# A change to a kernel

A Trainium2 kernel in raw Bass. Each change is traced through the code before it is run; then its result is given, and at the end why.

## The inputs

From the reference program:

~~~python
kernel_name = 'mk_decoder_preln_d1_seqx_r4_23ee3c'
~~~

The reference program's inputs, by name, type and shape:

~~~text
x: float32 [4, 512, 512]
ctx_512: float32 [4, 512, 128]
L0_attn_weight_qkv: float32 [3072, 512]
L0_attn_weight_proj: float32 [512, 2048]
L0_ffn_gate_w: float32 [8, 512]
L0_ffn_w1: float32 [8, 352, 512]
L0_ffn_w2: float32 [8, 352, 512]
L0_ffn_w3: float32 [8, 512, 352]
L0_ffn_sw1: float32 [704, 512]
L0_ffn_sw2: float32 [704, 512]
L0_ffn_sw3: float32 [512, 704]
~~~

## The kernel

This version passes the check below. Parts that the changes do not touch are left out, as marked.

~~~python
from collections import namedtuple
from contextlib import ExitStack
import concourse.bass as bass
from concourse import mybir
P = 128
ALU = mybir.AluOpType
ACT = mybir.ActivationFunctionType
AX_X = mybir.AxisListType.X
F32 = mybir.dt.float32
F32R = mybir.dt.float32r
BF16 = mybir.dt.bfloat16
BATCH, SEQ, HID = 4, 512, 512
TOK_TILES = SEQ // P
TILES = BATCH * TOK_TILES
KC = HID // P
GROUPS, QPG, D = 4, 4, 128
# ... lines 17 to 19 left out
ATT_SCALE = float(D) ** -0.5
# ... lines 21 to 24 left out
class Count:
    def __init__(self, sem, start=0):
        self.sem, self.start, self.n = sem, start, 0
    def mark(self, ins):
        ins.then_inc(self.sem, 1)
        self.n += 1
        return self.start + self.n
    def seal(self, eng, ins):
        eng.wait_ge(self.sem, self.mark(ins))
# ... lines 34 to 43 left out
S_FIRST = 28
# ... lines 45 to 47 left out
for at, us in ((6, (0, 1)), (7, (2, 3)), (8, (4, 5)), (10, (10, 11)), (11, (12, 13)), (12, (14, 15)), (18, (24, 25)),
               (19, (26, 27))):
    START_END[3, at] = [("first_s", u) for u in us]
for at, us in ((9, (6, 7)), (13, (16, 17)), (17, (20, 21))):
# ... lines 52 to 112 left out
def products(pe, dst, pairs):
    for n, (lhs, rhs) in enumerate(pairs):
        last = pe.matmul(dst, lhs, rhs, start=(n == 0), stop=(n == len(pairs) - 1))
    return last
# ... lines 117 to 140 left out
KV, XG, XD = 8, 4, 16
# ... lines 142 to 146 left out
S_UNITS = XG * TOK_TILES
VW = 32
# ... lines 149 to 158 left out
def cross_steps(m):
    ops = []
    for k in range(8):
        at = S_FIRST + S_UNITS * m + 2 * k
# ... lines 163 to 172 left out
X_TURNS = FIRST_TURNS + [op[1:] for item in range(ITEMS + 2) for op in cross_steps(item) if op[0] == "t"]
# ... lines 174 to 181 left out
EXPERTS, WIDE, SHARED = 8, 352, 704
# ... lines 183 to 188 left out
TOP = 2
N_ROUTED = (TOP * BATCH * SEQ - EXPERTS) // P + EXPERTS
N_SMALL = EXPERTS + 1
N_BIG = (N_ROUTED - N_SMALL) // 2
assert 2 * N_BIG + N_SMALL == N_ROUTED
# ... lines 194 to 199 stand in the diff
TAIL_TILES = 5
HEAD_TILES = TILES - TAIL_TILES
N_Y = HEAD_TILES + N_ROUTED + TAIL_TILES
RING = 3
Y_RING = 4
# ... lines 205 to 210 stand in the diff
    for t in range(HEAD_TILES):
        steps += [Step(t, n, t, n == 0, n == 1) for n in range(2)]
    x = HEAD_TILES
    for s in range(N_SLOT):
        for _ in range(2 if COLUMN[s] < N_BIG else 1):
# ... lines 216 to 220 left out
FFN = ffn_steps()
N_FFN = len(FFN)
N_LOAD = 2 + N_SLOT + 2
LOAD_FIRST = [min(i for i, s in enumerate(FFN) if s.load == n) for n in range(N_LOAD)]
LOAD_LAST = [max(i for i, s in enumerate(FFN) if s.load == n) for n in range(N_LOAD)]
X_FIRST = [min(i for i, s in enumerate(FFN) if s.x == n) for n in range(N_Y)]
X_LAST = [max(i for i, s in enumerate(FFN) if s.x == n) for n in range(N_Y)]
TAIL_AT = X_FIRST[HEAD_TILES + N_ROUTED]
def routed(n):
    return n - HEAD_TILES if HEAD_TILES <= n < HEAD_TILES + N_ROUTED else None
def tile_of(n):
    return n if n < HEAD_TILES else n - N_ROUTED
def tiles_of(s):
    return [routed(FFN[i].x) for i in range(LOAD_FIRST[2 + s], LOAD_LAST[2 + s] + 1)]
# ... lines 235 to 242 left out
TURNS = [("g", 0), ("x", 0)] + [("g", t) for t in range(1, EARLY_LOGITS)]
# ... lines 244 to 246 left out
PICK_STEP = LAST_LOGITS + 1
RANK_STEP = PICK_STEP + 2
# ... lines 249 to 253 left out
def build(nc, x, ctx_in, w_qkv_t, w_proj_t, gate_t, w1_t, w2_t, w3_t, kinds, out):
# ... lines 255 to 262 left out
    with ExitStack() as whole:
        def sem(name):
            return whole.enter_context(nc.semaphore(name))
        def keep(name, shape, dt=F32):
            return whole.enter_context(nc.sbuf_tensor(name, shape, dt))
        ps = whole.enter_context(nc.psum_tensor("ps", [P, 8, 512], F32))
# ... lines 269 to 302 left out
        s_res = sem("s_res")
        S_BANK, T_BANK, O_BANK, G_BANK = 0, 2, 4, 6
# ... lines 305 to 336 left out
        s_fn = sem("s_fn")
        s_gt = sem("s_gt")
        s_gh = sem("s_gh")
        s_ft = sem("s_ft")
        s_fh = sem("s_fh")
        s_fl = sem("s_fl")
# ... lines 343 to 356 stand in the diff
        s_b1, s_b2, s_b3 = (sem(f"s_b{n}") for n in (1, 2, 3))
        s_h1 = sem("s_h1")
        s_h2 = sem("s_h2")
        s_si = sem("s_si")
# ... lines 361 to 370 left out
        H1, H2, HT, HY, TURN, LOGIT, RANK = 0, 1, 2, 3, 5, 7, 7
        XST, XS, XO, XT = 0, 3, 6, 7
        def first_bank(u):
            return (G_BANK if u < LATE_FIRST else S_BANK) + u % 2
        pa = ExitStack()
        def sba(name, shape, dt=F32):
            return pa.enter_context(nc.sbuf_tensor(name, shape, dt))
        xh = sba("xh", [P, KC, BATCH * SEQ], F32R)
        xl = sba("xl", [P, KC, BATCH * SEQ], F32R)
# ... lines 380 to 408 left out
        def sbb(name, shape, dt=F32):
            return pb.enter_context(nc.sbuf_tensor(name, shape, dt))
# ... lines 411 to 423 left out
        k3 = sbb("k3", [P, KV, SEQ])
        q3 = sbb("q3", [P, 4, 2, SEQ])
        o_t = sbb("o_t", [P, 2, SEQ])
        xp = sbb("xp", [P, 2, XG, TOK_TILES, SEQ])
# ... lines 428 to 430 left out
        pc = ExitStack()
        def sbc(name, shape, dt=F32):
            return pc.enter_context(nc.sbuf_tensor(name, shape, dt))
        def block_of_weights(n):
            w12h, w3h = sbc(f"w12h{n}", [P, KC, 2, WIDE], F32R), sbc(f"w3h{n}", [P, WC, HID], F32R)
            with ExitStack() as come:
                w12_raw = come.enter_context(nc.sbuf_tensor(f"w12_raw{n}", [P, KC, 2, WIDE], F32))
                w3_raw = come.enter_context(nc.sbuf_tensor(f"w3_raw{n}", [P, WC, HID], F32))
            w12l, w3l = sbc(f"w12l{n}", [P, KC, 2, WIDE], F32R), sbc(f"w3l{n}", [P, WC, HID], F32R)
            return w12_raw, w3_raw, w12h, w12l, w3h, w3l
        pd = ExitStack()
        fn_all = pd.enter_context(nc.sbuf_tensor("fn_all", [P, TILES, HID], F32))
        pd.close()
        weights_2 = block_of_weights(2)
# ... lines 445 to 452 stand in the diff
        hl = sbc("hl", [P, 2, WC, P], F32R)
        logit = sbc("logit", [P, TILES, EXPERTS])
        gprob = sbc("gprob", [P, TILES, EXPERTS])
        ghit = sbc("ghit", [P, TILES, EXPERTS])
# ... lines 457 to 459 left out
        share = sbc("share", [P, TOP, TILES])
        pick = sbc("pick", [P, TOP, TILES, EXPERTS])
        chosen = sbc("chosen", [P, TILES, EXPERTS], BF16)
        place_f = sbc("place_f", [P, TOP, TILES])
        place = sbc("place", [P, TOP, TILES], mybir.dt.int32)
# ... lines 465 to 476 left out
        slot_i = sbc("slot_i", [P, N_SLOT], mybir.dt.int32)
        num_i = sbc("num_i", [P, N_BIG], mybir.dt.int32)
        number = sbc("number", [P, N_SLOT])
        back = sbc("back", [P, N_SMALL])
        rev = sbc("rev", [P, EXPERTS])
        full = sbc("full", [P, 2, THRESHOLDS])
        upto = sbc("upto", [P, EXPERTS, EXPERTS])
# ... lines 484 to 496 stand in the diff
        m_way = nc.dram_tensor("m_way", (2, 2, 2, 2, SEQ), F32).ap()
        block = whole.enter_context(nc.Block())
        @block.sync
        def _(sp):
# ... lines 501 to 506 left out
            for g in range(GROUPS - 1):
# ... lines 508 to 512 left out
            sp.wait_ge(s_q, N_QKV * GROUPS)
# ... lines 514 to 518 left out
            def to_rows(way, hi, lo, s_hi, s_lo, value, s_kept):
                low_at = 1 if hi is k_hi else 2
                sp.wait_ge(s_hi, value)
                for n in {0, 1, 2} - {low_at}:
                    sp.dma_start(way[n * XD:(n + 1) * XD].rearrange("d j n -> (d j) n"), hi[:, :]).then_inc(s_kept, 16)
                sp.wait_ge(s_lo, value)
                sp.dma_start(way[low_at * XD:(low_at + 1) * XD].rearrange("d j n -> (d j) n"), lo[:, :])\
                    .then_inc(s_kept, 16)
# ... lines 527 to 536 left out
            def take_keys(b, part):
                kvs = slice(part * KV // 2, (part + 1) * KV // 2)
                sp.wait_ge(s_xks, 48 * (b + 1))
                if b:
                    sp.wait_ge(s_st, S_UNITS * (KV * (b - 1) + kvs.stop))
# ... lines 542 to 544 left out
            def take_queries(m):
# ... lines 546 to 548 left out
                for side in range(2):
                    at = m % 2 * XG + side
                    sp.dma_start(q3[side * SLOT:side * SLOT + X_PART, m % 4, :, :],
                                 q_way[m // 2 % 2, :, at:at + 3:2, :]).then_inc(s_xq3[m % 4], 16)
# ... lines 553 to 564 left out
            for side in range(2):
                sp.dma_start(k3[side * SLOT + X_PART:side * SLOT + X_ROWS, :, :],
                             q3[0:2, 0, 0:1, :].to_broadcast([2, KV, SEQ])).then_inc(s_one, 16)
# ... lines 568 to 578 left out
            def load_piece(which, load):
                buf = load % RING
                if 2 <= load < 2 + N_SLOT:
                    col = COLUMN[load - 2]
                    block = sp.value_load(slot_i[0:1, col:col + 1], min_val=0, max_val=EXPERTS - 1)
                else:
                    block = EXPERTS + (load if load < 2 else load - 2 - N_SLOT)
                if load >= RING:
                    last = LOAD_LAST[load - RING]
                    if which < 2:
                        sp.wait_ge((s_h1, s_h2)[which], last + 1)
                    else:
                        sp.wait_ge(s_y, last + 1)
                if which < 2:
                    sp.dma_start(w12_raw[buf][:, :, which, :], (w1_v, w2_v)[which][:, :, bass.ds(block * WIDE, WIDE)])\
                        .then_inc(s_wd[which][buf], 16)
# ... lines 595 to 615 stand in the diff
                if m + 3 < ITEMS:
                    take_queries(m + 3)
                if m % KV == KV // 2 and m + KV < ITEMS:
                    take_keys(m // KV + 1, 0)
                if m % KV == 0 and m:
                    take_keys(m // KV, 1)
                for kind, n in turns_in(m, 4):
                    if kind == "q":
                        keep_queries(n)
                    else:
# ... lines 626 to 655 stand in the diff
                        load_piece(1, load)
                for load in range(RING, N_LOAD):
                    if LOAD_LAST[load - RING] == i - 2:
                        load_piece(2, load)
                for q in range(N_ROUTED):
                    if X_LAST[HEAD_TILES + q] == i - 2:
                        keep_rows(q)
            for b in range(2):
                sp.wait_ge(s_mix, TOP * TOK_TILES * (b + 1))
                sp.dma_start(out_v[b], res[:, b * TOK_TILES:(b + 1) * TOK_TILES, :]).then_inc(s_out, 16)
            for t in range(2 * TOK_TILES, TILES, 2):
                sp.wait_ge(s_yd, t + 2)
                sp.wait_ge(s_mix, TOP * (t + 2))
# ... lines 669 to 672 left out
        def _(pool):
# ... lines 674 to 679 left out
            for t in (ident, ident_b):
                pool.affine_select(out=t[:, :], in_=t[:, :], compare_op=ALU.not_equal, fill=1.0, base=0,
                                   pattern=[[-1, P]], channel_multiplier=1).then_inc(s_cst, 1)
            pool.affine_select(out=mask[:, :], in_=mask[:, :], compare_op=ALU.is_ge, fill=MASKED, base=0,
                               pattern=[[-1, P]], channel_multiplier=1).then_inc(s_cst, 1)
# ... lines 685 to 691 left out
            pool.wait_ge(s_q, N_QKV * GROUPS)
# ... lines 693 to 695 left out
            def both_parts(raw, hi, lo, s_hi, s_lo, n):
                pool.tensor_tensor(hi[:, :].bitcast(F32R), raw[:, :], one.to_broadcast([P, SEQ]), ALU.mult).then_inc(s_hi, 1)
# ... lines 698 to 714 left out
            def order_keys(b):
# ... lines 716 to 719 left out
                pool.tensor_tensor(ctx_p[:, :, :].rearrange("p t (d k) -> p t d k", d=XD),
                                   ctx_s[:, :, :].rearrange("p t (k d) -> p t d k", d=XD),
                                   one.unsqueeze(2).unsqueeze(3).to_broadcast(shape), ALU.mult).then_inc(s_cp, 1)
            def build_values(b):
                pool.wait_ge(s_ctx, 16 * b + 16)
                if b >= 2:
                    pool.wait_ge(s_xpv, KV * (b - 1))
                ctx_h = ctx_s[:, :, :].rearrange("p t (k d) -> p k t d", k=KV)
                shape = [P, TOK_TILES, XD]
                for kv in range(KV):
                    ins = pool.tensor_tensor(vx[:, b % 2, kv, :, 0:XD], ctx_h[:, kv],
                                             one.unsqueeze(2).to_broadcast(shape), ALU.mult)
                ins.then_inc(s_vx, 1)
            def split_maxima(m):
# ... lines 734 to 737 left out
                pool.tensor_tensor(xm[:, m % 2, :, 0, :].bitcast(F32R), value,
                                   one.unsqueeze(2).to_broadcast([P, 2, 2 * TOK_TILES]), ALU.mult).then_inc(s_mh, 1)
# ... lines 740 to 742 left out
            def add_result(n):
                pool.wait_ge(s_od, n + 1)
                at = n % KV * XG * XD
                dst = res[:, :, :].rearrange("p (b t) c -> p b t c", b=BATCH)[:, n // KV, :, at:at + XG * XD]
# ... lines 747 to 750 left out
            split_queries(0)
            clear_values(0)
            build_values(0)
            split_queries(1)
# ... lines 755 to 763 stand in the diff
                    power_next(b)
                if b == BATCH - 1 and 4 <= kv < 7:
                    power(kv - 4, 2 * BATCH + kv - 3)
                if m == 0:
# ... lines 768 to 779 left out
                tiles = slice(0, TOK_TILES)
                pool.wait_ge(s_var, BATCH + b + 2)
                pool.tensor_tensor(rstd[:, tiles], norm["ve"][:, tiles], half[:, :], ALU.pow).then_inc(s_pow, 1)
            for m in range(ITEMS + 2):
# ... lines 784 to 789 stand in the diff
            pool.affine_select(out=before_t[:, :], in_=ones_b[:, :], compare_op=ALU.is_gt, fill=0.0, base=0,
                               pattern=[[1, P]], channel_multiplier=-1).then_inc(s_num, 1)
            pool.tensor_copy(number[:, 0:N_BIG], num_i[:, :]).then_inc(s_num, 1)
            for i in range(N_SMALL):
                pool.memset(number[:, N_BIG + i:N_BIG + i + 1], float(N_BIG + i // 2)).then_inc(s_num, 1)
# ... lines 795 to 799 left out
            numbers = number[:, 0:EXPERTS]
            pool.tensor_scalar(rev[:, :], numbers, -1.0, float(EXPERTS), ALU.mult, ALU.add).then_inc(s_num, 1)
            pool.tensor_scalar(back[:, :], number[:, 0:N_SMALL], -1.0, float(N_SMALL - 1), ALU.mult, ALU.add)\
                .then_inc(s_num, 1)
# ... lines 804 to 816 stand in the diff
                t, r = mixed_tile(n)
                if n >= 8:
                    pool.wait_ge(s_mix, n - 7)
                pool.indirect_dma_start(mixed[:, n % 8, :], None, rows_y,
                                        bass.IndirectOffsetOnAxis(ap=place[:, r, t:t + 1], axis=0))\
                    .then_inc(s_back[n % 8], 16)
        @block.tensor
        def _(pe):
# ... lines 825 to 835 left out
            def project(piece, b, bank):
                toks = slice(b * SEQ, (b + 1) * SEQ)
                products(pe, ps[:, G_BANK + bank, :],
# ... lines 839 to 844 left out
            def scores(u):
# ... lines 846 to 848 left out
                for q, kk in ((qh, kh), (qh, kl), (ql, kh)):
                    ins = pe.matmul(ps[:, S_BANK + u % 2, 0:w], q[:, h, i * P:w], kk[:, b % 2, 0:w],
                                    start=False, stop=True, skip_group_check=True)
                ins.then_inc(s_s, 1)
# ... lines 853 to 867 left out
            def chain_taken(g, place, c):
# ... lines 869 to 871 left out
                elif before[0][0][0] == "out":
                    i, b = before[0][0][1:]
                    pe.wait_ge(s_res, TILES * g + b * TOK_TILES + i + 2)
# ... lines 875 to 878 left out
            def turn_up(kind, n):
                if kind == "k":
                    pe.wait_ge(s_cp, n + 1)
                    for i in range(TOK_TILES):
                        ins = turned(pe, ps[:, XT, i * P:(i + 1) * P],
                                     ctx_p[:, i, :], ident[:, :])
                elif kind == "q":
                    pe.wait_ge(s_xn2, TOK_TILES * (n // (KV // 2) + 1))
                    at = n % (KV // 2) * P
                    for i in range(TOK_TILES):
                        ins = turned(pe, ps[:, XT, i * P:(i + 1) * P],
                                     xn[:, i, at:at + P], ident[:, :])
                else:
                    pe.wait_ge(s_ml, n + 1)
                    ins = turned(pe, ps[0:32, XT, 0:P], xm[:, n % 2].rearrange("p s l h -> p (s l h)"), ident[:, :])
                ins.then_inc({"k": s_kt, "q": s_qt, "m": s_mt}[kind], 1)
            def score(u, bank):
                m = u // S_UNITS
                if u % S_UNITS == 0:
                    pe.wait_ge(s_xk3[m % KV // (KV // 2)], 32 * (m // KV + 1))
# ... lines 899 to 901 left out
                pe.matmul(ps[:, bank, :], q3[rows, m % 4, h // 2, i * P:(i + 1) * P].bitcast(F32R),
                          k3[rows, m % KV, :].bitcast(F32R), start=True, stop=True).then_inc(s_xs, 1)
# ... lines 904 to 913 left out
            def group(g, place):
                for op, c, t, k in walk(place):
# ... lines 916 to 931 left out
                    elif op[0] == "turn":
                        pe.wait_ge(s_pn, N_UNIT * g + op[1] + 1)
                        pe.wait_ge(s_tl, turns_done(g, t) - 1)
                        for j in range(op[1] % TOK_TILES + 1):
                            ins = turned(pe, ps[:, T_BANK + (1 + t) % 2, j * P:(j + 1) * P],
                                               probs[op[1] % 4][:, j * P:(j + 1) * P], ident[:, :])
                        ins.then_inc(s_t, 1)
# ... lines 939 to 979 left out
            pe.wait_ge(s_res, GROUPS * TILES + 1)
            def cross(m):
                for op in cross_steps(m):
                    if op[0] == "t":
                        kind, n = op[1:]
                        at = X_TURNS.index((kind, n))
                        if X_TURNS[at - 1][0] == "o":
                            pe.wait_ge(s_od, X_TURNS[at - 1][1] + 1)
                        else:
                            pe.wait_ge(s_ta, taken(*X_TURNS[at - 1]))
                        if kind != "o":
                            turn_up(kind, n)
                        else:
                            pe.wait_ge(s_oe, n + 1)
                            for i in range(TOK_TILES):
                                ins = turned(pe, ps[:, XT, i * P:(i + 1) * P], o_t[:, n % 2, i * P:(i + 1) * P],
                                             ident[:, :])
                            ins.then_inc(s_ot, 1)
# ... lines 998 to 1011 left out
                    elif op[0] == "pv":
                        j, n = op[1], m - 1
                        if j == 0:
                            pe.wait_ge(s_vx, n // KV + 1)
# ... lines 1016 to 1018 left out
                        for h in range(XG):
                            ins = pe.matmul(ps[VW * h:VW * (h + 1), XO, :], vx[:, n // KV % 2, n % KV, j, :],
                                            xp[:, n % 2, h, j, :], start=(j == 0), stop=(j == TOK_TILES - 1),
                                            tile_position=(0, VW * h))
                        if j == TOK_TILES - 1:
                            ins.then_inc(s_xpv, 1)
# ... lines 1025 to 1027 left out
            def bank_of_turn(kind, n):
                at = TURNS.index((kind, n))
# ... lines 1030 to 1033 left out
            def turn_row(bank, src):
                for c in range(KC):
                    ins = turned(pe, ps[:, bank, c * P:(c + 1) * P], src[:, c * P:(c + 1) * P], ident[:, :])
                return ins
            def turn_for_logits(t):
                pe.wait_ge(s_fn, t + 1)
                turn_row(bank_of_turn("g", t), fn_all[:, t, :]).then_inc(s_gt, 1)
            def turn_x(n):
                bank = bank_of_turn("x", n)
                if routed(n) is not None:
                    q = routed(n)
                    pe.wait_ge(s_xr[q % 4], 16 * (q // 4) + 16)
                    src = mixed[:, q % 4, :]
                elif n < HEAD_TILES:
                    src = fn_all[:, n, :]
                else:
                    pe.wait_ge(s_fn, TILES + TAIL_TILES)
                    src = fn[:, tile_of(n) - HEAD_TILES, :]
                turn_row(bank, src).then_inc(s_ft, 1)
            def logits(t):
# ... lines 1054 to 1056 left out
                for c in range(KC):
                    ins = pe.matmul(gate_ps[:, t, :], xg[:, t % 2, c, :], gate_s[:, c, :], start=(c == 0), stop=True,
                                    skip_group_check=True)
                ins.then_inc(s_lg, 1)
            def ranks():
                pe.wait_ge(s_pick, 1)
                every = chosen[:, :, :].rearrange("p t e -> p (t e)")
                pe.matmul(rank_ps[:, 0:EXPERTS * TILES], before_t[:, :], every, start=True, stop=True)
                for n in range(1, TILES + 1):
# ... lines 1066 to 1071 stand in the diff
                first = LOAD_FIRST[step.load] == i
                if X_FIRST[step.x] == i:
                    pe.wait_ge(s_fl, step.x + 1)
                for k in range(2):
                    if first:
                        pe.wait_ge((s_b1, s_b2)[k], step.load + 1)
                    if i:
                        pe.wait_ge((s_si, s_hd)[k], i)
                    products(pe, ps[:, (H1, H2)[k], 0:WIDE],
                             [(f[:, xb, c, :], w[buf][:, c, k, :])
                              for w, f in ((w12h, x_h), (w12l, x_h), (w12h, x_l)) for c in range(KC)])\
                        .then_inc((s_h1, s_h2)[k], 1)
# ... lines 1084 to 1086 left out
            def turn_hidden(i):
# ... lines 1088 to 1090 left out
                for k in range(WC):
                    n = P if k + 1 < WC else ROWS_LAST
                    ins = turned(pe, ps[0:n, HT, k * P:(k + 1) * P], hid[:, i % 2, k * P:k * P + n], ident[:, :])
                ins.then_inc(s_ht, 1)
            def results(i):
# ... lines 1096 to 1098 left out
                if LOAD_FIRST[step.load] == i:
                    pe.wait_ge(s_b3, step.load + 1)
# ... lines 1101 to 1108 left out
                for m, (lhs, rhs) in enumerate(pairs):
                    ins = pe.matmul(ps[:, HY + n % 2, :], lhs, rhs, start=(step.opens and m == 0),
                                    stop=(step.closes and m == len(pairs) - 1))
                ins.then_inc(s_y, 1)
# ... lines 1113 to 1118 left out
            for i in range(N_FFN):
# ... lines 1120 to 1125 left out
                    turn_hidden(i - 1)
                if len(logits_in(i)):
                    logits(logits_in(i)[-1])
                if i >= 2:
# ... lines 1130 to 1135 stand in the diff
        @block.scalar
        def _(act):
            act.nop().then_inc(s_exp, 1)
            act.nop().then_inc(s_te, 1)
# ... lines 1140 to 1148 left out
            def take(piece, b, bank):
                name = PROJ_ORDER[piece]
                src = ps[:, G_BANK + bank, :]
                if piece == 0:
                    ins = act.copy(kh[:, b % 2, :], src)
                elif piece == 1:
                    ins = act.copy(v_t[:, :], src)
                else:
                    ins = act.mul(qh[:, name, :], src, ATT_SCALE)
                return ins
# ... lines 1159 to 1237 left out
            def high_x(n):
                act.wait_ge(s_ft, n + 1)
# ... lines 1240 to 1243 left out
            def high_w(which, load):
                buf = load % RING
                act.wait_ge(s_wd[which][buf], 16 * (load // RING) + 16)
# ... lines 1247 to 1249 left out
                else:
                    act.copy(w3h[buf][:, :, :], w3_raw[buf][:, :, :]).then_inc(s_a3, 1)
            def silu(i):
                act.wait_ge(s_h1, i + 1)
# ... lines 1254 to 1261 left out
            def take_result(n):
# ... lines 1263 to 1266 left out
                act.copy(y_s[:, q % Y_RING, :], ps[:, HY + n % 2, :]).then_inc(s_ya, 1)
# ... lines 1268 to 1297 left out
        def _(dve):
            dve.nop().then_inc(s_res, 1)
# ... lines 1300 to 1317 left out
            def low_chain(piece, b, bank, value):
                dve.wait_ge(s_q, value)
                src = ps[:, G_BANK + bank, :]
                if piece == 0:
                    ins = dve.tensor_tensor(kl[:, b % 2, :], src, kh[:, b % 2, :].bitcast(F32), ALU.subtract)
                else:
                    h = PROJ_ORDER[piece]
                    ins = dve.scalar_tensor_tensor(ql[:, h, :], src, ATT_SCALE, qh[:, h, :].bitcast(F32), ALU.mult,
                                                   ALU.subtract)
                ins.then_inc(s_ql, 1)
# ... lines 1328 to 1371 left out
            def query(b, t):
                at = "p (a d j) -> p a j d"
                dve.tensor_scalar(xn[:, t, :].rearrange(at, d=XD, j=2 * XG),
                                  res_b[:, b, t, :].rearrange("p (a j d) -> p a j d", d=XD, j=2 * XG), mv[:, t, 0:1],
                                  rstd[:, t:t + 1], ALU.subtract, ALU.mult).then_inc(s_xn2, 1)
# ... lines 1377 to 1405 left out
            def group(g, place, base):
# ... lines 1407 to 1410 left out
                for op, c, t, k in walk(place):
                    if op[0] == "moments":
                        dve.wait_ge(s_res, TILES * g + TOK_TILES + 1)
# ... lines 1414 to 1416 left out
                    elif op[0] == "queries":
                        dve.wait_ge(s_q, N_QKV * GROUPS)
# ... lines 1419 to 1456 left out
                    elif op[0] == "out":
                        tile = op[2] % BATCH * TOK_TILES + op[1]
                        dve.wait_ge(s_g, chains_done(g, c))
                        dve.tensor_tensor(res[:, tile, :], ps[:, G_BANK + c % 2, :], res[:, tile, :], ALU.add)\
                           .then_inc(s_res, 1)
# ... lines 1462 to 1465 left out
            base = count.n
# ... lines 1467 to 1473 left out
            def norm_piece(b, kv, k):
                if b == BATCH - 1:
                    if 2 <= kv < 5 and k % 2:
                        if k == 1:
                            dve.wait_ge(s_to, KV * (kv - 1))
# ... lines 1479 to 1490 left out
                if (kv, k) in QUERY_AT:
                    t = QUERY_AT.index((kv, k))
                    if t == 0:
                        dve.wait_ge(s_qt, KV // 2 * (b + 1))
# ... lines 1495 to 1521 left out
            def normal_row(dst, t):
                normal(dst, t).then_inc(s_fn, 1)
# ... lines 1524 to 1527 left out
            def low_w(which, load):
                buf = load % RING
                dve.wait_ge((s_a1, s_a2, s_a3)[which], load + 1)
# ... lines 1531 to 1535 left out
            def gated(i):
                dve.wait_ge(s_h2, i + 1)
                dve.wait_ge(s_si, i + 1)
                dve.tensor_tensor(hid[:, i % 2, :], ps[:, H2, 0:WIDE], hid[:, i % 2, :], ALU.mult).then_inc(s_hd, 1)
# ... lines 1540 to 1543 left out
            def add_result(n):
                t = tile_of(n)
                dve.wait_ge(s_y, X_LAST[n] + 1)
                if n == N_Y - 1:
                    dve.wait_ge(s_mix, TOP * TILES)
                dve.tensor_tensor(res[:, t, :], ps[:, HY + n % 2, :], res[:, t, :], ALU.add).then_inc(s_yd, 1)
            def mix(n):
# ... lines 1551 to 1556 left out
                dve.scalar_tensor_tensor(res[:, t, :], mixed[:, n % 8, :], share[:, r, t:t + 1], res[:, t, :],
                                         ALU.mult, ALU.add).then_inc(s_mix, 1)
            def spread(t):
# ... lines 1560 to 1562 left out
            def softmax_and_picks():
                dve.wait_ge(s_lg, TILES)
                count.seal(dve, dve.tensor_reduce(gmax[:, :], gate_ps, AX_X, ALU.max))
                dve.tensor_tensor(logit[:, :, :], gate_ps, spread(gmax[:, :]), ALU.subtract).then_inc(s_lb, 1)
# ... lines 1567 to 1581 left out
            def places():
                square = [P, 2, EXPERTS, EXPERTS]
                dve.wait_ge(s_rank, 1)
                count.seal(dve, dve.tensor_copy(total[:, :], rank_ps[:, EXPERTS * TILES:]))
                count.seal(dve, dve.tensor_tensor(grid[:, :, :, :],
                                                  total[:, :].unsqueeze(1).unsqueeze(3).to_broadcast(square),
                                                  full[:, :, :].unsqueeze(2).to_broadcast(square), ALU.is_gt))
                count.seal(dve, dve.tensor_reduce(counts_e[:, :, :], grid[:, :, :, :], AX_X, ALU.add))
                count.seal(dve, dve.tensor_tensor(counts_e[:, 0, :], counts_e[:, 0, :], counts_e[:, 1, :], ALU.subtract))
                count.seal(dve, dve.tensor_tensor(grid[:, :, :, :], upto[:, :, :].unsqueeze(1).to_broadcast(square),
                                                  counts_e[:, :, :].unsqueeze(2).to_broadcast(square), ALU.mult))
                count.seal(dve, dve.tensor_reduce(ends[:, :, :], grid[:, :, :, :], AX_X, ALU.add))
                count.seal(dve, dve.tensor_tensor(begins[:, :, :], ends[:, :, :], counts_e[:, :, :], ALU.subtract))
                count.seal(dve, dve.tensor_scalar(limit[:, :], counts_e[:, 1, :], float(BIG), None, ALU.mult))
                count.seal(dve, dve.tensor_scalar(shift[:, :], begins[:, 0, :], -float(P), float((N_ROUTED - 1) * P),
                                                  ALU.mult, ALU.add))
                count.seal(dve, dve.scalar_tensor_tensor(shift[:, :], ends[:, 1, :], -float(BIG), shift[:, :],
                                                         ALU.mult, ALU.add))
                count.seal(dve, dve.tensor_scalar(total[:, :], begins[:, 1, :], float(BIG), None, ALU.mult))
                rank = rank_ps[:, 0:EXPERTS * TILES].rearrange("p (t e) -> p t e", t=TILES)
                count.seal(dve, dve.tensor_tensor(ghit[:, :, :], rank, per_tile(limit[:, :]), ALU.is_ge))
                count.seal(dve, dve.tensor_tensor(ghit[:, :, :], ghit[:, :, :], per_tile(shift[:, :]), ALU.mult))
                count.seal(dve, dve.tensor_tensor(gpos[:, :, :], rank, per_tile(total[:, :]), ALU.add))
                count.seal(dve, dve.tensor_tensor(ghit[:, :, :], ghit[:, :, :], gpos[:, :, :], ALU.add))
# ... lines 1606 to 1612 stand in the diff
                def along(t, n):
                    return t.unsqueeze(2).to_broadcast([P, n, EXPERTS])
                small = slot_f[:, N_BIG:]
                count.seal(dve, dve.tensor_tensor(grid_s[:, :, :], along(number[:, :], N_SLOT), over(ends[:, 1, :], N_SLOT),
# ... lines 1617 to 1622 left out
                count.seal(dve, dve.scalar_tensor_tensor(small, small, float(EXPERTS), free_f[:, :], ALU.subtract, ALU.mult))
# ... lines 1624 to 1626 left out
            for t in range(EARLY_LOGITS):
                normal_row(fn_all[:, t, :], t)
# ... lines 1629 to 1631 left out
            for t in logits_in(0):
                normal_row(fn_all[:, t, :], t)
            moments(dve, count, res_b[:, BATCH - 1], norm, TILES - TOK_TILES, TOK_TILES, s_var)
            low_w(2, 0)
            for i in range(N_FFN):
                ahead = FFN[i + 1].load if i + 1 < N_FFN and LOAD_FIRST[FFN[i + 1].load] == i + 1 else None
# ... lines 1638 to 1646 left out
                for t in logits_in(i + 1):
                    normal_row(fn_all[:, t, :], t)
                if i:
                    low_hidden(i - 1)
                if i and LOAD_FIRST[FFN[i].load] == i:
                    low_w(2, FFN[i].load)
                if i >= 2 and FFN[i - 2].closes and routed(FFN[i - 2].y) is None:
                    add_result(FFN[i - 2].y)
                if i == PICK_STEP:
# ... lines 1656 to 1663 stand in the diff
                    mix(n)
            low_hidden(N_FFN - 1)
            add_result(N_Y - 1)
def kernel(x, ctx_512, L0_attn_weight_qkv, L0_attn_weight_proj, L0_ffn_gate_w, L0_ffn_w1, L0_ffn_w2, L0_ffn_w3,
# ... lines 1668 to 1672 left out
    def rows(experts, shared):
        experts = np.asarray(experts)
        n = experts.shape[0] * experts.shape[1]
        all_rows = np.zeros((ROWS_PAD, HID), f32)
        all_rows[:n] = experts.reshape(n, HID)
# ... lines 1678 to 1701 left out
~~~

## The check

Each version is built for the chip and then run in the instruction-level simulator with its race detector on. The run must end, and the outputs must be finite and agree with the reference within bounds. A version can fail by a data race, a semaphore race, a deadlock, NaN or inf, wrong values, a read of memory that it has not written, or a refusal by the build. The simulator fills memory that was never written with NaN and refuses most reads of bytes that still belong to an earlier tile. The race detector takes semaphore waits and drains, with what follows from them, as order. Queue order serves between TensorE's matmuls and transposes, except in the row-tile case below; on another engine it does not order a compute instruction's write after an earlier compute instruction's read, whatever the distance. It also counts as data races, when nothing orders them, two engines on one PSUM bank and 32-partition quadrant, reads included; two matmuls from different row tiles of one tiling mode into one bank and quadrant; and two Pool instructions in which different Q7 cores both read or both write the same 16 partitions, the cores being counted from each operand's start partition. A wait on an engine's compute instruction covers its earlier compute instructions. Most reads of SBUF or PSUM bytes last written under another tensor's name are refused, padding included.

## Change 1, to the kernel above

~~~diff
--- before.py
+++ after.py
@@ -194,6 +194,7 @@
 N_SLOT = N_BIG + N_SMALL
 BIG = 2 * P
 SORTED = N_ROUTED * P
+N_WHOSE = N_ROUTED + N_ROUTED % 2
 THRESHOLDS = BATCH * SEQ // BIG
 WC = 3
 ROWS_LAST = WIDE - 2 * P
@@ -205,6 +206,10 @@
 SMALL_AT = [(2 * i + 1) * N_SLOT // (2 * N_SMALL) for i in range(N_SMALL)]
 BIG_AT = [s for s in range(N_SLOT) if s not in SMALL_AT]
 COLUMN = {s: n for n, s in enumerate(BIG_AT + SMALL_AT)}
+def row_of(q):
+    s = FFN[X_FIRST[HEAD_TILES + q]].load - 2
+    col, second = COLUMN[s], q - tiles_of(s)[0]
+    return col * BIG + second * P if col < N_BIG else N_BIG * BIG + (col - N_BIG) * P
 Step = namedtuple("Step", "x load y opens closes")
 def ffn_steps():
     steps = []
@@ -343,14 +348,18 @@
         s_lg = sem("s_lg")
         s_la = sem("s_la")
         s_lb = sem("s_lb")
-        s_zero = sem("s_zero")
-        s_blank = sem("s_blank")
         s_num = sem("s_num")
+        s_ids = sem("s_ids")
+        s_kept = sem("s_kept")
+        s_row = sem("s_row")
+        s_rhot = sem("s_rhot")
+        s_thot = sem("s_thot")
+        s_tok = sem("s_tok")
+        s_who = sem("s_who")
+        s_idx = sem("s_idx")
         s_pick = sem("s_pick")
         s_rank = sem("s_rank")
-        s_place = sem("s_place")
         s_tab = sem("s_tab")
-        s_sort = sem("s_sort")
         s_xr = [sem(f"s_xr{n}") for n in range(4)]
         s_wd = [[sem(f"s_w{k}{n}") for n in range(RING)] for k in (1, 2, 3)]
         s_a1, s_a2, s_a3 = (sem(f"s_a{n}") for n in (1, 2, 3))
@@ -445,8 +454,12 @@
         x_h = sbc("x_h", [P, 2, KC, P], F32R)
         x_l = sbc("x_l", [P, 2, KC, P], F32R)
         xg = sbc("xg", [P, 2, KC, P])
+        with ExitStack() as come:
+            tile_hot = come.enter_context(nc.sbuf_tensor("tile_hot", [P, TOP, TILES, N_WHOSE], F32R))
         y_s = sbc("y_s", [P, Y_RING, HID])
         fn = sbc("fn", [P, TAIL_TILES, HID])
+        with ExitStack() as come:
+            row_hot = come.enter_context(nc.sbuf_tensor("row_hot", [P, TOP, TILES, P], F32R))
         mixed = sbc("mixed", [P, 8, HID])
         hid = sbc("hid", [P, 2, WIDE])
         hh = sbc("hh", [P, 2, WC, P], F32R)
@@ -484,13 +497,21 @@
         before_t = sbc("before_t", [P, P], BF16)
         ones_b = sbc("ones_b", [P, P], BF16)
         gate_s = sbc("gate_s", [P, KC, EXPERTS])
+        steps_i = sbc("steps_i", [P, P], mybir.dt.int32)
+        steps_f = sbc("steps_f", [P, P])
+        tok_i = sbc("tok_i", [P, TILES], mybir.dt.int32)
+        tok_f = sbc("tok_f", [P, TILES])
+        part_i = sbc("part_i", [P, 2, TOP, TILES], mybir.dt.int32)
+        part_f = sbc("part_f", [P, 2, TOP, TILES])
+        whose = sbc("whose", [P, N_WHOSE], mybir.dt.int32)
         weights_1 = block_of_weights(1)
         weights = [block_of_weights(0), weights_1, weights_2]
         w12_raw, w3_raw, w12h, w12l, w3h, w3l = ([w[k] for w in weights] for k in range(6))
         pc.close()
         gate_ps = ps[:, LOGIT, 0:EXPERTS * TILES].rearrange("p (t e) -> p t e", t=TILES)
         rank_ps = ps[:, RANK, 0:EXPERTS * (TILES + 1)]
-        rows_x = nc.dram_tensor("rows_x", (SORTED, HID), F32).ap()
+        whose_ps = ps[:, RANK, 2 * P:2 * P + N_WHOSE]
+        rows_n = nc.dram_tensor("rows_n", (BATCH * SEQ, HID), F32).ap()
         rows_y = nc.dram_tensor("rows_y", (SORTED, HID), F32).ap()
         k_way = nc.dram_tensor("k_way", (2, X_PART, KV, SEQ), F32).ap()
         q_way = nc.dram_tensor("q_way", (2, X_PART, 2 * XG, SEQ), F32).ap()
@@ -595,21 +616,14 @@
                 else:
                     sp.dma_start(w3_raw[buf][:, :, :], w3_t[bass.ds(block * WIDE, WC * P), :]
                                  .rearrange("(i p) n -> p i n", p=P)).then_inc(s_wd[which][buf], 16)
-            def row_of(q):
-                s = FFN[X_FIRST[HEAD_TILES + q]].load - 2
-                col, second = COLUMN[s], q - tiles_of(s)[0]
-                return col * BIG + second * P if col < N_BIG else N_BIG * BIG + (col - N_BIG) * P
-            def take_rows(q):
-                if q >= 4:
-                    sp.wait_ge(s_ft, HEAD_TILES + q - 4 + 1)
-                sp.dma_start(mixed[:, q % 4, :], rows_x[row_of(q):row_of(q) + P, :]).then_inc(s_xr[q % 4], 16)
             def keep_rows(q):
                 sp.wait_ge(s_ya, q + 1)
                 sp.dma_start(rows_y[row_of(q):row_of(q) + P, :], y_s[:, q % Y_RING, :]).then_inc(s_ys[q % Y_RING], 16)
-            def blank(q):
-                if q == 0:
-                    sp.wait_ge(s_zero, 1)
-                sp.dma_start(rows_x[q * P:(q + 1) * P, :], w3_raw[0][:, 0, :]).then_inc(s_blank, 16)
+            def keep_normal(t):
+                sp.wait_ge(s_fn, t + 1)
+                if t >= 2:
+                    sp.wait_ge(s_h1, t // 2)
+                sp.dma_start(rows_n[t * P:(t + 1) * P, :], fn_all[:, t, :]).then_inc(s_kept, 16)
             for m in range(ITEMS):
                 if m + 1 < ITEMS:
                     move_maxima(m + 1)
@@ -626,30 +640,21 @@
                         keep_keys(n)
                         if n + 1 < BATCH:
                             context(n + 1)
-                for q in (2 * (m - KV - 1), 2 * (m - KV - 1) + 1):
-                    if 0 <= q < N_ROUTED:
-                        blank(q)
                 if m >= ITEMS - 2:
                     load_piece(m - (ITEMS - 2), 0)
-            sp.wait_ge(s_blank, 16 * N_ROUTED)
             load_piece(2, 0)
             sp.wait_ge(s_to, ITEMS)
             sp.dma_start(gate_s[:, :, :], gate_v).then_inc(s_gw, 16)
             for which in range(3):
                 load_piece(which, 1)
+            for t in range(TILES):
+                keep_normal(t)
             sp.wait_ge(s_tab, 1)
-            sp.wait_ge(s_sort, 16 * TOP * TILES)
-            for q in range(2):
-                take_rows(q)
+            sp.wait_ge(s_kept, 16 * TILES)
             sp.wait_ge(s_ft, HEAD_TILES)
             for which in range(3):
                 load_piece(which, 2)
-            for q in range(2, 4):
-                take_rows(q)
             for i in range(N_FFN + 2):
-                for q in range(4, N_ROUTED):
-                    if X_FIRST[HEAD_TILES + q - 4] == i + 1:
-                        take_rows(q)
                 for load in range(RING, N_LOAD):
                     if LOAD_LAST[load - RING] == i:
                         load_piece(0, load)
@@ -755,9 +760,6 @@
             split_maxima(0)
             def cross(m):
                 b, kv = m // KV, m % KV
-                if m == KV:
-                    pool.wait_ge(s_res, GROUPS * TILES + 1)
-                    pool.memset(w3_raw[0][:, 0, :], 0.0).then_inc(s_zero, 1)
                 if m + 1 < ITEMS:
                     split_maxima(m + 1)
                 if kv == 1 and b < BATCH - 1:
@@ -784,6 +786,11 @@
                 cross(m)
             pool.wait_ge(s_to, ITEMS)
             power(BATCH - 1, 3 * BATCH)
+            pool.iota(steps_i[:, :], pattern=[[1, P]], base=0, channel_multiplier=0).then_inc(s_ids, 1)
+            pool.iota(tok_i[:, :], pattern=[[P, TILES]], base=0, channel_multiplier=1).then_inc(s_ids, 1)
+            pool.wait_ge(s_ids, 2)
+            pool.tensor_copy(steps_f[:, :], steps_i[:, :]).then_inc(s_ids, 1)
+            pool.tensor_copy(tok_f[:, :], tok_i[:, :]).then_inc(s_ids, 1)
             pool.iota(num_i[:, :], pattern=[[1, N_BIG]], base=0, channel_multiplier=0).then_inc(s_num, 1)
             pool.memset(ones_b[:, :], 1.0).then_inc(s_num, 1)
             pool.wait_ge(s_num, 2)
@@ -804,13 +811,21 @@
             for k in range(2):
                 pool.tensor_scalar(full[:, k, :], number[:, 0:THRESHOLDS], float(BIG), float(k * P), ALU.mult, ALU.add)\
                     .then_inc(s_num, 1)
-            pool.wait_ge(s_place, 1)
-            pool.wait_ge(s_blank, 16 * N_ROUTED)
-            pool.wait_ge(s_fn, TILES)
-            for t in range(TILES):
-                for r in range(TOP):
-                    pool.indirect_dma_start(rows_x, bass.IndirectOffsetOnAxis(ap=place[:, r, t:t + 1], axis=0),
-                                            fn_all[:, t, :], None).then_inc(s_sort, 16)
+            pool.wait_ge(s_ids, 4)
+            for r in range(TOP):
+                pool.wait_ge(s_thot, r + 1)
+                pool.tensor_tensor(tile_hot[:, r], tile_hot[:, r].bitcast(F32),
+                                   tok_f[:, :].unsqueeze(2).to_broadcast([P, TILES, N_WHOSE]), ALU.mult)\
+                    .then_inc(s_tok, 1)
+            pool.wait_ge(s_idx, 1)
+            pool.wait_ge(s_kept, 16 * TILES)
+            for q in range(N_ROUTED):
+                if q >= 4:
+                    pool.wait_ge(s_ft, HEAD_TILES + q - 4 + 1)
+                at = row_of(q) // P
+                pool.indirect_dma_start(mixed[:, q % 4, :], None, rows_n,
+                                        bass.IndirectOffsetOnAxis(ap=whose[:, at:at + 1], axis=0))\
+                    .then_inc(s_xr[q % 4], 16)
             for n in range(Y_RING):
                 pool.wait_ge(s_ys[n], 16 * len(range(n, N_ROUTED, Y_RING)))
             for n in range(TOP * TILES):
@@ -1066,6 +1081,12 @@
                     ins = pe.matmul(rank_ps[:, EXPERTS * n:], ones_b[:, :], every[:, 0:EXPERTS * (TILES + 1 - n)],
                                     start=False, stop=True, skip_group_check=True)
                 ins.then_inc(s_rank, 1)
+            def whose_rows():
+                pe.wait_ge(s_rhot, TOP)
+                pe.wait_ge(s_tok, TOP)
+                ins = products(pe, whose_ps, [(row_hot[:, r, t, :], tile_hot[:, r, t, :])
+                                              for r in range(TOP) for t in range(TILES)])
+                ins.then_inc(s_who, 1)
             def hidden(i):
                 step = FFN[i]
                 buf, xb = step.load % RING, step.x % 2
@@ -1130,6 +1151,8 @@
                     results(i - 2)
                 if i == RANK_STEP:
                     ranks()
+                if i == RANK_STEP + 2:
+                    whose_rows()
             turn_hidden(N_FFN - 1)
             results(N_FFN - 2)
             results(N_FFN - 1)
@@ -1606,7 +1629,25 @@
                 for r in range(TOP):
                     count.seal(dve, dve.tensor_tensor(pick[:, r], pick[:, r], ghit[:, :, :], ALU.mult))
                     count.seal(dve, dve.tensor_reduce(place_f[:, r, :], pick[:, r], AX_X, ALU.add))
-                dve.tensor_copy(place[:, :, :], place_f[:, :, :]).then_inc(s_place, 1)
+                count.seal(dve, dve.tensor_copy(place[:, :, :], place_f[:, :, :]))
+                count.mark(dve.tensor_scalar(part_i[:, 0], place[:, :, :], P - 1, None, ALU.bitwise_and))
+                count.seal(dve, dve.tensor_scalar(part_i[:, 1], place[:, :, :], P.bit_length() - 1, None,
+                                                  ALU.logical_shift_right))
+                dve.tensor_copy(part_f[:, :, :, :], part_i[:, :, :, :]).then_inc(s_row, 1)
+            def row_ones():
+                square, tall = [P, TILES, P], [P, TILES, N_WHOSE]
+                dve.wait_ge(s_ids, 4)
+                dve.wait_ge(s_row, 1)
+                for r in range(TOP):
+                    dve.tensor_tensor(tile_hot[:, r], part_f[:, 1, r, :].unsqueeze(2).to_broadcast(tall),
+                                      steps_f[:, 0:N_WHOSE].unsqueeze(1).to_broadcast(tall), ALU.is_equal)\
+                        .then_inc(s_thot, 1)
+                for r in range(TOP):
+                    dve.tensor_tensor(row_hot[:, r], part_f[:, 0, r, :].unsqueeze(2).to_broadcast(square),
+                                      steps_f[:, :].unsqueeze(1).to_broadcast(square), ALU.is_equal).then_inc(s_rhot, 1)
+            def whose_row():
+                dve.wait_ge(s_who, 1)
+                dve.tensor_copy(whose[:, :], whose_ps).then_inc(s_idx, 1)
             def slots():
                 def over(t, n):
                     return t.unsqueeze(1).to_broadcast([P, n, EXPERTS])
@@ -1656,8 +1697,12 @@
                     softmax_and_picks()
                 if i == RANK_STEP:
                     places()
+                if i == RANK_STEP + 1:
+                    row_ones()
                 if i == RANK_STEP + 2:
                     slots()
+                if i == RANK_STEP + 3:
+                    whose_row()
                 if TAIL_AT - 1 - TAIL_TILES <= i < TAIL_AT - 1:
                     normal_row(fn[:, i - (TAIL_AT - 1 - TAIL_TILES), :], HEAD_TILES + i - (TAIL_AT - 1 - TAIL_TILES))
                 for n in range(mixed_before(i), mixed_before(i + 1)):
~~~

### Trace

**1. The hunks in order.**
- Constants: N_WHOSE is added; `row_of` moves to module level.
- Semaphores: `s_zero`, `s_blank`, `s_place`, `s_sort` go; `s_ids`, `s_kept`, `s_row`, `s_rhot`, `s_thot`, `s_tok`, `s_who`, `s_idx` come.
- SBUF: `tile_hot` lies over the start of `y_s`, `row_hot` over `mixed`; seven small tensors come before `weights_1`.
- PSUM and DRAM: `whose_ps` in bank 7; `rows_n` replaces `rows_x`.
- SP: `take_rows` and `blank` go; `keep_normal` comes.
- Pool: the zero memset and the scatter go; iotas, the token multiply and gathers come.
- PE: `whose_rows` at RANK_STEP + 2.
- DVE: place split into parts, `row_ones` at RANK_STEP + 1, `whose_row` at RANK_STEP + 3.

**2. Constants.** N_ROUTED = 4088 // 128 + 8 = 39, so N_WHOSE = 40, N_SMALL = 9, N_BIG = 15, N_SLOT = 24, SORTED = 4992. The largest row start is 15·256 + 8·128 = 4864, so `at` = 38 < 40. `row_of` reads FFN and `tiles_of` only when called, after both exist.

**3. Overlays.** `tile_hot` takes 2·16·40·4 = 5120 bytes, inside `y_s` (4·512·4 = 8192), so it stays off `fn`. `row_hot` takes 2·16·128·4 = 16384 bytes, exactly `mixed` (8·2048), so it stays off `hid`.
Who writes `mixed` next? The Pool gathers, behind `pool.wait_ge(s_idx, 1)`; `s_idx` follows DVE's wait on `s_who`, which follows PE's last read of `row_hot`.
`y_s` is written by ACT for routed results only, which need a gathered tile and so lie behind the same chain. Each later reader finds bytes written under its own name: every gather fills a `mixed` slot and every copy a `y_s` slot.

**4. Small tensors.** They add 512 + 512 + 64 + 64 + 256 + 256 + 160 = 1824 bytes, moving `weights_1` and `weights_0` up. The total cannot be formed from the printed lines; the growth is small. Could the move bring `weights_0` onto live cross-attention bytes? The old memset wrote `w3_raw[0]` at m = KV, mid-cross, so that buffer already lay clear of them; whether higher addresses stay clear depends on unprinted allocations.

**5. Removed blocks and their waits.** At m = KV, Pool lost `s_res >= GROUPS * TILES + 1`. Does `add_result` need it? It waits `s_od`, which depends on PE's cross work, and PE itself waits that `s_res` value before `cross`. SP's wait on `s_blank` guarded row blanking and `w3_raw[0]` as a DMA source; both uses are gone, so `load_piece(2, 0)` has no earlier read of that tensor left to follow. `s_place` ordered `place` for Pool: the final gathers now sit behind `s_idx`, a later DVE instruction, which covers the `place` copy.

**6. `fn_all` under `weights_2`.** The load of piece 2 overwrites `fn_all`. Its readers are logits turns, x turns of the 11 head tiles, and now `keep_normal`. SP waits `s_tab` (after all logits), `s_kept >= 256` and `s_ft >= 11` before `load_piece(which, 2)`. All three kinds are closed. Sixteen DMAs share `s_kept`, but only the full total 256 is awaited; the Trainium skill's warning on intermediate DMA counts is therefore not met.

**7. `keep_normal` trips.** t = 0 waits `s_fn >= 1`; t = 8 waits `s_fn >= 9` and `s_h1 >= 4`; t = 15 waits 16 and 7. `s_h1 >= 7` needs steps 0 to 6, which use loads 0 and 1, already issued by SP. Load 2 is first used at step 22. No cycle appears here.

**8. Ids.** Two iotas raise `s_ids` to 2, Pool waits 2, two copies raise it to 4. DVE waits 4 before `steps_f`, Pool waits 4 before `tok_f`. The iotas follow `s_to >= ITEMS` and `power`, the place where `num_i` was already written.

**9. Place parts.** `seal` on the `place` copy waits. The AND is only marked, then the shift is sealed; that wait counts both. The shift is 8 − 1 = 7, the mask 127. Int32 goes in and out, and the Trainium skill gives bit ops as exact on raw 32-bit lanes, with raw immediates. The float copy increments `s_row`, and `row_ones` waits for it.

**10. One-hots.** Shapes are [P, 16, 40] and [P, 16, 128], broadcasts matching. DVE marks `s_thot` per r; Pool waits r + 1, multiplies `tile_hot[:, r]` in place by the token id and marks `s_tok`. PE waits `s_rhot >= 2` and `s_tok >= 2`. Both operands are SBUF, so Pool is legal. They are written as F32R.

**11. PSUM bank 7.** `whose_ps` is columns 256 to 295; ranks use 0 to 135. Its first matmul clears the bank's bits, but the rank group is finished. Might DVE still be reading `rank_ps`? All its reads are in `places()`, before the DVE instructions that raise `s_rhot`, so PE's write follows. `whose_row` reads after `s_who`. The 32 products form one start-to-stop group with K = 128, M = 128, N = 40.

**12. Values.** Each place is unique, so an entry gets at most one token id; empty ones sum to 0 and gather row 0, whose result no `place` picks. Ids reach 2047, 11 bits. Does F32R hold 11 bits? The kernel's three-product hi/lo split suggests it, but the Trainium skill does not say how many bits survive. This is a residual doubt.

**13. Gathers.** q = 0 to 3 go at once into separate slots and semaphores. q = 4 waits `s_ft >= 12`, the turn of routed tile 0; q = 38 waits 46, that of q = 34. PE's `16 * (q // 4) + 16` matches, with one DMA in flight per semaphore. `rows_n` is ordered by `s_kept`. The later result gathers into `mixed` wait the full `s_ys` totals, after every routed turn.

**14. Deadlock.** DVE iteration RANK_STEP + 1 feeds Pool, then PE at the end of RANK_STEP + 2, then DVE at RANK_STEP + 3. Pool's number work precedes its `s_thot` wait, so `slots()` is not held. PE must reach `whose_rows` before `turn_x(11)`, which is wanted near step 20 or 21. RANK_STEP and the turn schedule are left out; the 22 head steps leave plausible room, and slot choice at RANK_STEP + 2 already had to precede load 2.

**15. Weighing.** No certain fault was found. The riskiest new access is the gather into `mixed` over `row_hot`, closed by `pool.wait_ge(s_idx, 1)`. Residual doubts are F32R precision, space, and the hidden step schedule. A pass is expected.

Verdict before the run: it passes the check (chance of passing: 79 in 100).

### Result

The version passed the check. It also gave the right result on a Trainium2 chip.

## Why change 1 passed

A near version was refused by the build:

~~~text
AssertionError: tensor_tensor on nc.gpsimd: is_equal with in0 dt.float32, in1 dt.float32 and out dt.float32r has no Pool-engine datapath: with a floating-point out the Pool engine runs only pow, or add, subtract and mult on floating-point inputs (neuron-cc: NCC_IBIR766 "the Pool engine only supports pow/add/subtract/mult for float TensorTensor", or NCC_IXCG966 / NCC_IXCG083 when in0 is a 32- or 64-bit integer); use nc.vector.tensor_tensor
  line 1742, in kernel: build(nc, *args, out)
  line 674, in build: @block.gpsimd
  line 815, in _: pool.tensor_tensor(tile_hot[:, r].bitcast(F32R), part_f[:, 1, r, :].unsqueeze(2).to_broadcast(spread),
~~~

From that version to this one (the hunks that bear on the fault; 4 others are left out):

~~~diff
--- before.py
+++ after.py
@@ -354,4 +355,5 @@
         s_rhot = sem("s_rhot")
         s_thot = sem("s_thot")
+        s_tok = sem("s_tok")
         s_who = sem("s_who")
         s_idx = sem("s_idx")
@@ -810,14 +813,9 @@
                     .then_inc(s_num, 1)
             pool.wait_ge(s_ids, 4)
-            pool.wait_ge(s_row, 1)
-            spread = [P, TILES, N_ROUTED]
-            for r in range(TOP):
-                pool.tensor_tensor(tile_hot[:, r].bitcast(F32R), part_f[:, 1, r, :].unsqueeze(2).to_broadcast(spread),
-                                   steps_f[:, 0:N_ROUTED].unsqueeze(1).to_broadcast(spread), ALU.is_equal)\
-                    .then_inc(s_thot, 1)
             for r in range(TOP):
                 pool.wait_ge(s_thot, r + 1)
-                pool.tensor_tensor(tile_hot[:, r].bitcast(F32R), tile_hot[:, r],
-                                   tok_f[:, :].unsqueeze(2).to_broadcast(spread), ALU.mult).then_inc(s_thot, 1)
+                pool.tensor_tensor(tile_hot[:, r], tile_hot[:, r].bitcast(F32),
+                                   tok_f[:, :].unsqueeze(2).to_broadcast([P, TILES, N_WHOSE]), ALU.mult)\
+                    .then_inc(s_tok, 1)
             pool.wait_ge(s_idx, 1)
             pool.wait_ge(s_kept, 16 * TILES)
@@ -1086,6 +1084,6 @@
             def whose_rows():
                 pe.wait_ge(s_rhot, TOP)
-                pe.wait_ge(s_thot, 2 * TOP)
-                ins = products(pe, whose_ps, [(row_hot[:, r, t, :].bitcast(F32R), tile_hot[:, r, t, :].bitcast(F32R))
+                pe.wait_ge(s_tok, TOP)
+                ins = products(pe, whose_ps, [(row_hot[:, r, t, :], tile_hot[:, r, t, :])
                                               for r in range(TOP) for t in range(TILES)])
                 ins.then_inc(s_who, 1)
@@ -1638,9 +1636,13 @@
                 dve.tensor_copy(part_f[:, :, :, :], part_i[:, :, :, :]).then_inc(s_row, 1)
             def row_ones():
-                square = [P, TILES, P]
+                square, tall = [P, TILES, P], [P, TILES, N_WHOSE]
                 dve.wait_ge(s_ids, 4)
                 dve.wait_ge(s_row, 1)
                 for r in range(TOP):
-                    dve.tensor_tensor(row_hot[:, r].bitcast(F32R), part_f[:, 0, r, :].unsqueeze(2).to_broadcast(square),
+                    dve.tensor_tensor(tile_hot[:, r], part_f[:, 1, r, :].unsqueeze(2).to_broadcast(tall),
+                                      steps_f[:, 0:N_WHOSE].unsqueeze(1).to_broadcast(tall), ALU.is_equal)\
+                        .then_inc(s_thot, 1)
+                for r in range(TOP):
+                    dve.tensor_tensor(row_hot[:, r], part_f[:, 0, r, :].unsqueeze(2).to_broadcast(square),
                                       steps_f[:, :].unsqueeze(1).to_broadcast(square), ALU.is_equal).then_inc(s_rhot, 1)
             def whose_row():
~~~

The easiest place to break is the building of the two one-hot tensors, because Pool, DVE and PE share the work. The near version issued `ALU.is_equal` on `nc.gpsimd` with two float32 inputs and a float32r output. The message states the rule for `tensor_tensor`: with a floating-point output Pool runs only pow, or add, subtract and mult on floating-point inputs. No skill page quoted for this case lists it.

In this version `row_ones` does both comparisons through `dve.tensor_tensor(tile_hot[:, r], ...)` and `dve.tensor_tensor(row_hot[:, r], ...)`. Pool keeps only the product of `tile_hot[:, r].bitcast(F32)` with `tok_f` under `ALU.mult`, which the message allows.

The move splits the chain over engines, and the semaphores follow it. DVE raises `s_thot` once per `r`, Pool waits `pool.wait_ge(s_thot, r + 1)` and raises `s_tok`, and PE waits `pe.wait_ge(s_tok, TOP)` and `pe.wait_ge(s_rhot, TOP)`. DVE's part waits for `s_ids` at 4 and `s_row` at 1.

The later gathers into `mixed`, over `row_hot`, stay behind `pool.wait_ge(s_idx, 1)`. The near version stopped in the build, so its other differences were not run.

The trace in hindsight. The forecast was right. Steps 3, 10 and 13 carried it: the overlays, the `s_thot` to `s_tok` chain and the gathers behind `s_idx`. Step 10 is false in "Both operands are SBUF, so Pool is legal": the refused `is_equal` also had SBUF operands; Pool is legal here because the operation is `ALU.mult` on floating-point inputs.

The recounts hold: 39 routed tiles, 1824 bytes, waits of 12 and 46 on `s_ft`. The pass settles space, the step schedule and, within the check's bounds, the float32r doubt of step 12. Step 4 rested on allocations left out, and step 14 guessed at RANK_STEP and the turn schedule.

To carry over. When elementwise work is placed on Pool, check the ALU operation together with its input and output dtypes, as well as the memory: a `tensor_tensor` comparison with a floating-point output is refused there, where a product of floating-point inputs is allowed.
